# A change to a kernel

A Trainium2 kernel in raw Bass. Each change is traced through the code before it is run; then its result is given, and at the end why.

## The inputs

The reference program's inputs, by name, type and shape:

~~~text
x: float32 [3125, 48]
src: int32 [53125]
dst: int32 [53125]
edge_attr_40: float32 [53125, 40]
edge_weight: float32 [53125]
node_type_119: int32 [3125]
node_vec: float32 [3125]
L0_gnn_timestep: float32 [1]
L0_gnn_Wtm: float32 [128, 128]
L0_gnn_btm: float32 [128]
L0_gnn_W_in: float32 [48, 144]
L0_gnn_b_in: float32 [144]
L0_gnn_g_in: float32 [144]
L0_gnn_be_in: float32 [144]
L0_gnn_Wt1: float32 [128, 432]
L0_gnn_bt1: float32 [432]
L0_gnn_Wc1: float32 [144, 432]
L0_gnn_bc1: float32 [432]
L0_gnn_g1: float32 [432]
L0_gnn_be1: float32 [432]
L0_gnn_Wt2: float32 [128, 144]
L0_gnn_bt2: float32 [144]
L0_gnn_Wc2: float32 [432, 144]
L0_gnn_bc2: float32 [144]
L0_gnn_g2: float32 [144]
L0_gnn_be2: float32 [144]
L0_gnn_W_out: float32 [144, 48]
L0_gnn_b_out: float32 [48]
L0_gnn_g_out: float32 [48]
L0_gnn_be_out: float32 [48]
L1_gnn_W_self1: float32 [48, 48]
L1_gnn_W_neigh1: float32 [48, 48]
L1_gnn_b1: float32 [48]
L1_gnn_W_self2: float32 [48, 48]
L1_gnn_W_neigh2: float32 [48, 48]
L1_gnn_b2: float32 [48]
L3_gnn_W1: float32 [48, 40]
L3_gnn_b1: float32 [48]
L3_gnn_W2: float32 [48, 48]
L3_gnn_b2: float32 [48]
L3_gnn_emb: float32 [119, 32]
L3_gnn_adaptW: float32 [32, 32]
L3_gnn_gamma: float32 [48]
L3_gnn_beta: float32 [48]
~~~

## The kernel

This version passes the check below. Parts that the changes do not touch are left out, as marked.

~~~python
from contextlib import ExitStack
import numpy as np
import concourse.bass as bass
from concourse import mybir
F32 = mybir.dt.float32
F16 = mybir.dt.float16
I32 = mybir.dt.int32
ALU = mybir.AluOpType
ACT = mybir.ActivationFunctionType
AX = mybir.AxisListType.X
N, E, C, RBF, NEL, GD = 3125, 53125, 48, 40, 119, 32
P = 128
NT = -(-N // P)
NP = NT * P
# ... lines 15 to 19 left out
WIN = 16
NWIN = -(-N // WIN)
NC = NWIN * WIN
CODE = 64
WCH = 4
NCHUNK = 4 * (-(-E // 512))
EP = NCHUNK * P
NB = NCHUNK // 4
QT = [6, 6, 6, 7]
QCOL = [0, 768, 1536, 2304]
QW = [768, 768, 768, NC - 2304]
# ... lines 31 to 42 left out
def build(nc, d, out):
    with ExitStack() as ctx:
        def sb(name, shape, dt):
            return ctx.enter_context(nc.sbuf_tensor(name, shape, dt))
        def sem(name):
            return ctx.enter_context(nc.semaphore(name))
        adj = sb("adj", [P, NT, NC], F16)
        big = sb("big", [P, 3600], F32)
        H = sb("H", [P, 7200], F16)
        S = sb("S", [P, 3, SW], F32)
        X = sb("X", [P, NT, C], F32)
        dinv_q = sb("dinv_q", [P, QMAX], F32)
        wreg = sb("wreg", [P, 1296], F32)
        bnst = sb("bnst", [P, M2, 8, 6], F32)
        mv = sb("mv", [P, M2, 2], F32)
        dinv = sb("dinv", [P, NT], F32)
        rdeg = sb("rdeg", [P, NT], F32)
        nvec = sb("nvec", [P, NT], F32)
        rtot = sb("rtot", [P, NT], F32)
        stat = sb("stat", [P, 2, NT], F32)
        sq = sb("sq", [P, C3], F32)
        comb = sb("comb", [P, C], F32)
        pidx = sb("pidx", [P, 1], F32)
        half = sb("half", [P, 1], F32)
        cols = sb("cols", [P, 31], F32)
# ... lines 68 to 74 stand in the diff
        TN1_d = nc.dram_tensor("emb_nodes", [NP, GD], F32, kind="Internal").ap()
        HV_d = nc.dram_tensor("hv_nodes", [NP, HROW], F32, kind="Internal").ap()
        DI_d = nc.dram_tensor("dinv_row", [NP], F32, kind="Internal").ap()
        R2_d = nc.dram_tensor("relu2", [R2, M2, NC], F32, kind="Internal").ap()
        R3_d = nc.dram_tensor("relu3", [R3, M3, NC], F32, kind="Internal").ap()
        ID_d = nc.dram_tensor("identity", [P, P], F16, kind="Internal").ap()
        bigC3 = big[:, :].rearrange("p (t f) -> p t f", f=C3)
        hA = big[:, 0:1200].rearrange("p (t f) -> p t f", f=C)
        hT = big[:, 1200:2400].rearrange("p (t f) -> p t f", f=C)
        hY = big[:, 2400:3600].rearrange("p (t f) -> p t f", f=C)
        H1 = H[:, 0:2400].rearrange("p (t g h f) -> p t g h f", g=1, h=2, f=C)
        H3 = H[:, :].rearrange("p (t g h f) -> p t g h f", g=3, h=2, f=C)
        Hf = H[:, :].bitcast(F32)
        HfC3 = Hf.rearrange("p (t f) -> p t f", f=C3)
# ... lines 89 to 97 stand in the diff
        embT = wreg[0:GD, 704:704 + NEL]
        adaT = wreg[0:GD, 824:824 + GD]
        tt12 = wreg[0:NEL, 856:856 + 64]
# ... lines 101 to 104 left out
        ident16 = wreg[:, 1040:1104].bitcast(F16)
        iota16 = wreg[:, 1104:1168].bitcast(F16)
        dst_i = big[:, 0:NCHUNK].bitcast(I32)
        src_i = big[:, NCHUNK:2 * NCHUNK].bitcast(I32)
        dst_f = big[:, 2 * NCHUNK:3 * NCHUNK]
        hi_f = big[:, 3 * NCHUNK:4 * NCHUNK]
# ... lines 111 to 119 stand in the diff
        ones1 = big[:, 3500:3501]
        mov = H[:, 0:3200].rearrange("p (b k n) -> p b k n", b=2, k=WCH)
        sta = H[:, 3200:4224].rearrange("p (b k n) -> p b k n", b=2, k=WCH)
        iota_w = H[:, 4224:4624]
        cmp_w = Hf[0:104, 2320:2320 + NWIN * 4].rearrange("p (g w) -> p g w", g=4)
        attr = Sflat[0:RBF, 0:1024].rearrange("p (b e) -> p b e", b=2)
        silu = Sflat[0:C + 1, 1024:2048].rearrange("p (b e) -> p b e", b=2)
        ones16 = H[:, 4624:4626]
        degrow = big[0:1, 0:NC]
        af = adj[:, :, :].rearrange("p a b -> p (a b)").bitcast(F32)
        iota_n = adj[:, 0, :]
        ohn = adj[:, 1:9, :].rearrange("p (b k) n -> p b k n", b=2)
        o0 = 9 * NC // 2
        ldst = af[:, o0:o0 + NCHUNK].bitcast(I32)
        lsrc_i = af[:, o0 + NCHUNK:o0 + 2 * NCHUNK].bitcast(I32)
        lsrc = af[:, o0 + 2 * NCHUNK:o0 + 3 * NCHUNK]
        lcw = af[:, o0 + 3 * NCHUNK:o0 + 4 * NCHUNK]
# ... lines 137 to 158 left out
        names = """in_small in_edges in_types in_x in_cw tables_tt tables_T t_onehot t_mm t_evac tn_stored
            consts ones_row c0_cmp c0_sum c0_ready keys_prep dve_step act_step pool_step
            t_emb t_mm1 t_rel t_mm2 bias_ready t_r
            key_ready onehots_built win_done win_evac
            attr_in0 attr_in1 z_done silu_done gate_done g_evac gstored0 gstored1 cw_ready
            pool_passed deg_h deg_mm deg_row deg_tr deg_col dinv_stored dinv_in
            var_ready std_ready h_scaled h_hi h_res h_ready spmm_done spmm_evac
            n1_done n1_evac nq_done nq_evac fe_done fe_evac r_stored bn_read
# ... lines 167 to 173 stand in the diff
        class Chain:
            def __init__(self, eng, semaphore):
# ... lines 176 to 180 left out
        block = ctx.enter_context(nc.Block())
        GCN_FEATURE = (1, 2)
# ... lines 183 to 188 stand in the diff
                eng.wait_ge(s["n1_done"], sum(QT[:q + 1]))
            elif i in GCN_FEATURE:
# ... lines 191 to 193 left out
        def bc(ap, n):
            return ap.broadcast_to(n)
        @block.sync
        def _(sp):
            def pb(name, n=P):
                return d[name][None, :].broadcast_to([n, d[name].shape[0]])
            small = [(wtm, d["Wtm"]), (wt1, d["Wt1"]), (wt2, d["Wt2"]), (embT, d["embT"]), (adaT, d["adaT"]),
                     (tt12[:, 0:GD], d["emb"]), (w1t[:, 0:C], d["W1T"]), (w2b[0:C, :], d["W2T"]),
                     (w2b[C:C + 1, :], d["b2"][None, :]), (b1c, d["b1"][:, None]),
                     (col("btm"), d["btm"][:, None]), (col("freq"), d["freq"][:, None]),
                     (col("tstep"), d["timestep"][None, :].broadcast_to([P, 1])), (nvec[:, :], d["node_vec"])]
# ... lines 205 to 210 stand in the diff
            sp.dma_start(X[:, :, :], d["x"].rearrange("(t p) f -> p t f", p=P)).then_inc(s["in_x"], 16)
            sp.wait_ge(s["ident_ready"], 1)
            sp.dma_start(ID_d, ident16).then_inc(s["ident_kept"], 16)
# ... lines 214 to 223 stand in the diff
                sp.dma_start(attr[:, par, :], d["edge_attr"][:, bass.ds(b * 512, 512)]).then_inc(s[f"attr_in{par}"], 16)
# ... lines 225 to 235 stand in the diff
            w = wreg
            for o, i in ((w[0:C, 0:C3], d["W_in"]), (w[C:C2P, 0:C3], d["W_in"]), (w[:, C3:2 * C3], pb("b_in")),
# ... lines 238 to 251 left out
            def ring_tiles(i, dram, rows, m):
                for t in range(NT):
# ... lines 254 to 257 left out
                    slot = Sflat[0:rows, (t % 4) * 512:(t % 4) * 512 + m * P].rearrange("p (m n) -> p m n", m=m)
                    sp.dma_start(slot[:, :, 0:wd], dram[:, :, P * t:P * t + wd]).then_inc(s[f"ring{t % 4}"], 16)
# ... lines 260 to 290 left out
            sp.wait_ge(s["ident_kept"], 16)
# ... lines 292 to 295 left out
            sp.dma_start(ldst, d["dst"]).then_inc(s["late_in"], 16)
            sp.dma_start(lsrc_i, d["src"]).then_inc(s["late_in"], 16)
            sp.dma_start(lcw, d["edge_weight"]).then_inc(s["late_in"], 16)
            sp.wait_ge(s["hv_ready"], 1)
            sp.dma_start(HV_d[:, 0:C].rearrange("(t p) f -> p t f", p=P), hT).then_inc(s["hv_stored"], 16)
            sp.wait_ge(s["e1_st0"], 16 * NB)
            sp.wait_ge(s["e1_st1"], 16 * NB)
            def load_late(b, par):
                sp.wait_ge(s["l_msg"], b + 1)
                sp.dma_start(lg[:, par, :, :].rearrange("p k f -> p (k f)"), G_d[bass.ds(b, 1), :, :].rearrange("o p f -> (o p) f")).then_inc(s[f"l_in{par}"], 16)
                sp.dma_start(le[:, par, :, :].rearrange("p k f -> p (k f)"), E1_d[bass.ds(b, 1), :, :].rearrange("o p f -> (o p) f")).then_inc(s[f"l_in{par}"], 16)
            with sp.Fori(0, NB // 2) as i:
# ... lines 308 to 315 left out
        def _(pool):
            g = nc.gpsimd
# ... lines 318 to 360 stand in the diff
            pool.wait_ge(s["late_in"], 48)
# ... lines 362 to 368 stand in the diff
                                         in_offset=bass.IndirectOffsetOnAxis(ap=lix[:, par, k:k + 1], axis=0)).then_inc(s[f"l_got{par}"], 16)
            with pool.Fori(0, NB // 2) as i:
                gather_dst(i * 2, 0)
                gather_dst(i * 2 + 1, 1)
        @block.vector
# ... lines 374 to 380 stand in the diff
            step(v.tensor_scalar(half[:, :], pidx[:, :], float(C), 1.0 / LOW - 1.0, ALU.is_ge, ALU.mult))
            step(v.tensor_scalar(half[:, :], half[:, :], 1.0, None, ALU.add))
            step(v.tensor_scalar(sq[:, 0:C], iota16[:, 0:C], pidx[:, 0:1], None, ALU.is_equal))
            step(v.tensor_scalar(sq[:, C:C + 1], pidx[:, :], -float(C), None, ALU.add))
            step(v.tensor_scalar(comb[:, :], iota16[:, 0:C], sq[:, C:C + 1], None, ALU.is_equal))
            step(v.tensor_tensor(comb[:, :], comb[:, :], sq[:, 0:C], ALU.add))
            step(v.tensor_scalar(comb[:, :], comb[:, :], half[:, 0:1], None, ALU.mult))
            v.tensor_scalar(ident16, iota16, pidx[:, 0:1], None, ALU.is_equal).then_inc(s["ident_ready"], 1)
# ... lines 389 to 392 left out
            step(v.tensor_scalar(ph, pidx[:, :], 64.0, float(np.pi / 2), ALU.is_ge, ALU.mult))
            step(v.tensor_tensor(kk, ang, ph, ALU.add))
            step(v.tensor_scalar(kk, kk, float(1 / (2 * np.pi)), 12582912.0, ALU.mult, ALU.add))
# ... lines 396 to 412 left out
            v.tensor_copy(tt12[:, GD:2 * GD], ps[0:NEL, 2, 0:GD]).then_inc(s["tables_tt"], 1)
            dve.wait_ge(s["in_types"], 16)
            v.tensor_scalar(onehot_t[0:NEL, :], typ[0:NEL, :], pidx[0:NEL, 0:1], None, ALU.is_equal).then_inc(s["t_onehot"], 1)
            for j in range(4):
                n = min(8, NT - 8 * j)
# ... lines 418 to 424 stand in the diff
            for k in range(4):
                v.tensor_scalar(cmp_w[:, k, :], wtab[0:104, :], last_f[:, k:k + 1], None, ALU.is_gt).then_inc(s["c0_cmp"], 1)
            dve.wait_ge(s["c0_sum"], 1)
            step(v.tensor_scalar(c0f, ps[0:1, 3, 0:NWIN], float(NCHUNK - WCH), None, ALU.min))
            v.tensor_copy(c0i, c0f).then_inc(s["c0_ready"], 1)
            step(v.tensor_copy(dst_f, dst_i))
            step(v.tensor_scalar(dst_i, src_i, 7, 6, ALU.arith_shift_right, ALU.logical_shift_left))
            step(v.tensor_copy(hi_f, dst_i))
            step(v.tensor_scalar(dst_i, src_i, P - 1, None, ALU.bitwise_and))
            v.tensor_copy(lo_f, dst_i).then_inc(s["keys_prep"], 1)
            dve.wait_ge(s["in_cw"], 16)
            def cutoff(wd, k, r, m, act_at):
# ... lines 437 to 441 left out
                step(v.tensor_scalar(r, r, float(-np.pi / 6), float(np.pi / 2), ALU.mult, ALU.add))
# ... lines 443 to 446 left out
                step(v.tensor_tensor(wd, r, m, ALU.mult))
            dve.wait_ge(s["keys_prep"], 1)
# ... lines 449 to 476 stand in the diff
                for t in range(NT):
                    wd = min(P, NC - P * t)
                    i = v.tensor_tensor(adj[0:wd, t, P * t:P * t + wd], adj[0:wd, t, P * t:P * t + wd], ident16[0:wd, 0:wd], op)
# ... lines 480 to 489 stand in the diff
            dve.wait_ge(s["deg_tr"], 1)
            step(v.memset(stat[:, 1, :], 1.0))
# ... lines 492 to 503 left out
            step(v.memset(Sflat[:, :], 0.0))
            def layernorm(out_h, tmp, gamma=None, beta=None, src=None):
                src = X[:, :, :] if src is None else src
# ... lines 507 to 518 left out
            def split(val, hview, scale=None):
                k = nsplit[0] = nsplit[0] + 1
                shape = list(val.shape)
                if scale is None:
                    dve.sem_inc(s["h_scaled"], 1)
                else:
                    v.tensor_tensor(val, val, bc(scale[:, :].unsqueeze(2), shape), ALU.mult).then_inc(s["h_scaled"], 1)
                    dve.wait_ge(s["h_scaled"], k)
                dve.wait_ge(s["h_hi"], k)
                if hview.shape[2] == 1:
                    v.tensor_tensor(val, val, hview[:, :, 0, 0, :], ALU.subtract).then_inc(s["h_res"], 1)
# ... lines 530 to 535 left out
            def bn_nodes(k, val, F, gB, bB):
                dve.wait_ge(s["bn_mm"], 2 * k + 1)
                step(v.tensor_scalar(sq[:, 0:F], ps[:, 4, 0:F], 1.0 / N, None, ALU.mult))
                v.tensor_tensor(val, val, bc(sq[:, 0:F].unsqueeze(1), [P, NT, F]), ALU.subtract).then_inc(s["bn_cent"], 1)
# ... lines 540 to 543 left out
                dve.sem_inc(s["var_ready"], 1)
# ... lines 545 to 550 left out
                dve.sem_inc(s["bn_aff"], 1)
# ... lines 552 to 566 left out
            def feature_conv(i, rows, m):
                for q in range(4):
                    for gi in range(3):
# ... lines 570 to 575 left out
                        bank = 2 * (u % 2)
# ... lines 577 to 590 left out
            def fold(i, rows, m, F, gc, bc_, win):
# ... lines 592 to 613 left out
                dst = bigC3 if F == C3 else hA
                for t in range(NT):
                    dve.wait_ge(s["cv_done"], NT * (i - 1) + t + 1)
                    v.tensor_tensor(dst[:, t, :], ps[:, 4 + t % 4, 0:F], wreg[:, m * F:(m + 1) * F], ALU.add).then_inc(s["cv_evac"], 1)
# ... lines 618 to 630 left out
            v.memset(Sflat[:, :], 0.0).then_inc(s["w1_ready"], 1)
            def node_quarters(i, fn):
                for q in range(4):
# ... lines 634 to 637 left out
                    dve.sem_inc(s["nq_evac"], 1)
# ... lines 639 to 646 left out
            dve.sem_inc(s["adj_noi"], 1)
# ... lines 648 to 650 left out
            dve.sem_inc(s["w1_ready"], 1)
            def self_term(layer, bB):
                for j in range(7):
# ... lines 654 to 656 left out
                    v.tensor_copy(Sflat[0:C, (k % 2) * 512:(k % 2) * 512 + n * P], ps[0:C, 4 + k % 2, 0:n * P]).then_inc(s["tr_evac"], 1)
                    dve.wait_ge(s["self_done"], k + 1)
                    v.tensor_tensor(hY[:, 4 * j:4 * j + n, :], ps[:, 6 + k % 2, 0:n * C].rearrange("p (t f) -> p t f", f=C),
                                    bc(bB.unsqueeze(1), [P, n, C]), ALU.add).then_inc(s["self_evac"], 1)
                dve.wait_ge(s["self_evac"], 7 * layer + 7)
            def sage(dst, relu):
                def fn(p_, t0, n):
                    a = hT[:, t0:t0 + n, :]
                    step(v.tensor_tensor(a, p_, bc(rdeg[:, t0:t0 + n].unsqueeze(2), [P, n, C]), ALU.mult))
                    step(v.tensor_tensor(a, a, hY[:, t0:t0 + n, :], ALU.add))
                    if relu:
                        step(v.tensor_scalar(dst[:, t0:t0 + n, :], a, 0.0, None, ALU.max))
                    else:
                        step(v.tensor_tensor(dst[:, t0:t0 + n, :], dst[:, t0:t0 + n, :], a, ALU.add))
                return fn
            layernorm(hA, hT)
            dve.sem_inc(s["ln_x"], 1)
            self_term(0, wreg[:, 2 * C:3 * C])
            split(hA, H1)
            step(v.memset(Sflat[:, :], 0.0))
            dve.sem_inc(s["padz"], 1)
            node_quarters(4, sage(hA, True))
            dve.sem_inc(s["ln_x"], 1)
            self_term(1, wreg[:, 5 * C:6 * C])
            split(hA, H1)
# ... lines 682 to 691 stand in the diff
            step(v.tensor_copy(nv[:, :, 1], nvec[:, :]))
            step(v.tensor_tensor(stat[:, 0, :], nvec[:, :], nv[:, :, 1], ALU.subtract))
            step(v.tensor_scalar(nv[:, :, 2], stat[:, 0, :], LOW, None, ALU.mult))
            dve.sem_inc(s["tot_in"], 1)
            dve.wait_ge(s["tot_mm"], 1)
            tr3 = big[0:4, 1200:1200 + NC] if False else Sflat[0:4, 0:SC * 384]
            for c in range(6):
                ins = v.tensor_copy(Sflat[0:4, c * SCW:(c + 1) * SCW], ps[0:4, c, 0:SCW])
# ... lines 700 to 712 left out
            diagonal(ALU.add).then_inc(s["adj_t"], 1)
            step(v.memset(Sflat[:, :], 0.0))
            dve.sem_inc(s["padz"], 1)
# ... lines 716 to 729 left out
            v.tensor_tensor(hT, hA, bc(nvec[:, :].unsqueeze(2), [P, NT, C]), ALU.mult).then_inc(s["hv_ready"], 1)
# ... lines 731 to 735 left out
            dve.sem_inc(s["l_msg"], 2)
            dve.sem_inc(s["l_res"], 2)
            base = step.n
            def message(b, par, first):
# ... lines 740 to 749 left out
                v.tensor_tensor(la[:, par, :], la[:, par, :], lcw[:, bass.ds(b * 4, 4)], ALU.mult).then_inc(s["dve_step"], 1)
                dve.wait_ge(s["dve_step"], n0 + 3)
                v.tensor_tensor(lm[:, par, :, :], lg[:, par, :, :], bc(la[:, par, :].unsqueeze(2), [P, 4, C]), ALU.add).then_inc(s["dve_step"], 1)
# ... lines 753 to 757 left out
                v.tensor_tensor(lm[:, par, :, :], lm[:, par, :, :], lmh[:, par, :, 0, :], ALU.subtract).then_inc(s["l_res"], 1)
# ... lines 759 to 779 left out
        def _(act):
            a = nc.scalar
            act.sem_inc(s["silu_done"], 2)
            act.sem_inc(s["win_evac"], 2)
# ... lines 784 to 786 left out
            a.activation(Sflat[:, NCHUNK:2 * NCHUNK], Sflat[:, NCHUNK:2 * NCHUNK], ACT.Sin).then_inc(s["t_emb"], 1)
            act.wait_ge(s["padz"], 1)
            def evac_window(w, par):
                act.wait_ge(s["win_done"], w + 3)
                a.activation(adj[:, :, bass.ds(w * WIN, WIN)], ps[:, par, 0:NT * WIN].rearrange("p (s x) -> p s x", x=WIN),
                             ACT.Copy).then_inc(s["win_evac"], 1)
# ... lines 793 to 823 left out
            def evac_quarters(i):
                for q in range(4):
# ... lines 826 to 829 left out
                    bank, hw = 2 * (u % 2), QW[q] // 2
                    a.activation(S[0:C2P, q % 2, 0:QW[q]].rearrange("p (c w) -> p c w", c=2), ps[0:C2P, bank:bank + 2, 0:hw],
                                 ACT.Copy).then_inc(s["spmm_evac"], 1)
# ... lines 833 to 868 left out
            evac_quarters(4)
            split(hA, H1)
# ... lines 871 to 885 stand in the diff
            evac_quarters(6)
            split(hA, H1)
# ... lines 888 to 891 left out
            def parts(b, par):
                act.wait_ge(s["l_msg"], b + 3)
                act.wait_ge(s["l_mm"], b + 1)
                a.activation(lmh[:, par, :, 0, :], lm[:, par, :, :], ACT.Copy).then_inc(s["l_hi"], 1)
                act.wait_ge(s["l_res"], b + 3)
                a.activation(lmh[:, par, :, 1, :], lm[:, par, :, :], ACT.Copy, scale=LOW).then_inc(s["l_lo"], 1)
            with act.Fori(0, NB // 2) as i:
                parts(i * 2, 0)
                parts(i * 2 + 1, 1)
            act.wait_ge(s["l_mm"], NB + 2)
            for c in range(SC):
                ins = a.activation(aggS[0:C2P, c * SCW:(c + 1) * SCW], ps[0:C2P, c, 0:SCW], ACT.Copy)
            ins = a.activation(aggS[0:C2P, NC:NP], ps[0:C2P, 0, 0:NP - NC], ACT.Copy, scale=0.0).then_inc(s["agg_evac"], 1)
            sqrt_served(NT)
        @block.tensor
        def _(pe):
            mm = nc.tensor.matmul
            for nm, n in (("win_done", 2), ("gate_done", 2), ("l_mm", 2)):
                pe.sem_inc(s[nm], n)
# ... lines 911 to 919 left out
            mm(ps[0:NEL, 2, 0:GD], embT, adaT, start=True, stop=True).then_inc(s["tables_T"], 1)
            pe.wait_ge(s["tables_tt"], 1)
            pe.wait_ge(s["t_onehot"], 1)
            for j in range(4):
                n = min(8, NT - 8 * j)
                for t in range(8 * j, 8 * j + n):
                    ins = mm(ps[:, 4 + j, 64 * (t % 8):64 * (t % 8) + 64], onehot_t[0:NEL, P * t:P * t + P], tt12, start=True, stop=True)
# ... lines 927 to 929 left out
            for k in range(4):
                ins = mm(ps[0:1, 3, 0:NWIN], ones1[0:104, :], cmp_w[:, k, :], start=(k == 0), stop=(k == 3))
            ins.then_inc(s["c0_sum"], 1)
            pe.wait_ge(s["c0_ready"], 1)
# ... lines 934 to 940 stand in the diff
                ins.then_inc(s["win_done"], 1)
            def gate_hidden(b, par):
# ... lines 943 to 951 left out
            with pe.Fori(0, NWIN // 4) as i:
# ... lines 953 to 965 left out
            pe.wait_ge(s["g_evac"], NB + 2)
            pe.wait_ge(s["adj_i"], 1)
# ... lines 968 to 971 left out
            ins.then_inc(s["deg_mm"], 1)
# ... lines 973 to 977 left out
            def spmm(i, q, gi, hview):
# ... lines 979 to 983 left out
                bank, hw = 2 * (u % 2), QW[q] // 2
# ... lines 985 to 1078 left out
            def self_product(layer, wv):
# ... lines 1080 to 1083 left out
                for j in range(7):
# ... lines 1085 to 1092 left out
                    for t in range(n):
                        ins = mm(ps[:, 6 + k % 2, C * t:C * t + C], Sflat[0:C, (k % 2) * 512 + t * P:(k % 2) * 512 + t * P + P], wv, start=True, stop=True)
                    ins.then_inc(s["self_done"], 1)
            pe.wait_ge(s["adj_noi"], 1)
            self_product(0, wreg[0:C, 0:C])
            node_conv(4, wreg[0:C2P, C:2 * C])
            self_product(1, wreg[0:C, 3 * C:4 * C])
# ... lines 1100 to 1115 stand in the diff
                for c in range(SC):
                    ins = mm(ps[0:4, c, 0:SCW], nv[:, t, :], adj[:, t, c * SCW:(c + 1) * SCW], start=(t == 0), stop=(t == NT - 1))
            ins.then_inc(s["tot_mm"], 1)
            pe.wait_ge(s["tot_in"], 2)
            for t in range(NT):
                wd = min(P, NC - P * t)
                at, done = P * t, 0
                srcs = Sflat[0:4, at:at + wd] if at + wd <= 6 * SCW else dinv_q[0:4, at - 6 * SCW:at - 6 * SCW + wd]
                ins = mm(ps[0:wd, 7, 4 * t:4 * t + 4], srcs, wreg[0:4, 288:292], start=True, stop=True)
            ins.then_inc(s["tot_mm"], 1)
            pe.wait_ge(s["adj_t"], 1)
            node_conv(6, comb[0:C2P, :])
            node_conv(7, comb[0:C2P, :])
            def scatter(b, par, first, last):
# ... lines 1130 to 1171 left out
    ins = {
        "x": xp, "src": by_chunk(arr("src"), NP - 1), "dst": by_chunk(arr("dst"), NP - 1),
        "edge_attr": attr, "edge_weight": by_chunk(arr("edge_weight"), 0.0),
        "node_type": types, "node_vec": by_tile(arr("node_vec")),
        "freq": np.concatenate([freqs, freqs]), "timestep": arr(L0 + "timestep"),
        "Wtm": arr(L0 + "Wtm"), "btm": arr(L0 + "btm"), "W_in": arr(L0 + "W_in"), "b_in": arr(L0 + "b_in"),
# ... lines 1178 to 1187 left out
        ins[nm] = by_block(arr(L0 + nm), M2)
    for nm in ("bc2", "bt2", "g2", "be2"):
        ins[nm] = by_block(arr(L0 + nm), M3)
# ... lines 1191 to 1200 left out
~~~

## The check

Each version is built for the chip and then run in the instruction-level simulator with its race detector on. The run must end, and the outputs must be finite and agree with the reference within bounds. A version can fail by a data race, a semaphore race, a deadlock, NaN or inf, wrong values, a read of memory that it has not written, or a refusal by the build. The simulator fills memory that was never written with NaN and refuses most reads of bytes that still belong to an earlier tile. The race detector takes semaphore waits and drains, with what follows from them, as order. Queue order serves between TensorE's matmuls and transposes, except in the row-tile case below; on another engine it does not order a compute instruction's write after an earlier compute instruction's read, whatever the distance. It also counts as data races, when nothing orders them, two engines on one PSUM bank and 32-partition quadrant, reads included; two matmuls from different row tiles of one tiling mode into one bank and quadrant; and two Pool instructions in which different Q7 cores both read or both write the same 16 partitions, the cores being counted from each operand's start partition. A wait on an engine's compute instruction covers its earlier compute instructions. Most reads of SBUF or PSUM bytes last written under another tensor's name are refused, padding included.

## Change 1, to the kernel above

~~~diff
--- before.py
+++ after.py
@@ -68,7 +68,7 @@
         bias2 = sb("bias2", [P, M2], F32)
         bias3 = sb("bias3", [P, M3], F32)
         e1st = sb("e1st", [P, 2, 2, GD], F32)
-        e1ix = sb("e1ix", [P, 2, 2], I32)
+        e1ix = sb("e1ix", [P, 2, 4], I32)
         ps = ctx.enter_context(nc.psum_tensor("ps", [P, 8, 512], F32))
         G_d = nc.dram_tensor("gate_edges", [NB, P, 4 * C], F32, kind="Internal").ap()
         E1_d = nc.dram_tensor("emb_src_edges", [NB, P, 4 * GD], F32, kind="Internal").ap()
@@ -89,9 +89,10 @@
         Hf1 = Hf[:, 0:1200].rearrange("p (t f) -> p t f", f=C)
         rst = big[:, 0:M2 * QMAX].rearrange("p (m w) -> p m w", w=QMAX)
         Sflat = S[:, :, :].rearrange("p a b -> p (a b)")
-        typ = big[:, 0:NP].bitcast(I32)
-        onehot_t = Hf[:, 0:NP]
-        tn = Sflat[:, 0:NT * 64].rearrange("p (t f) -> p t f", f=64)
+        early = adj[:, :, :].rearrange("p a b -> p (a b)").bitcast(F32)
+        typ = early[:, 0:NP].bitcast(I32)
+        onehot_t = early[:, NP:2 * NP]
+        tn = early[:, 2 * NP:2 * NP + NT * 64].rearrange("p (t f) -> p t f", f=64)
         wtm = wreg[:, 0:128]
         wt1 = wreg[:, 128:560]
         wt2 = wreg[:, 560:704]
@@ -111,9 +112,9 @@
         lo_f = big[:, 4 * NCHUNK:5 * NCHUNK]
         cw = big[:, 5 * NCHUNK:6 * NCHUNK]
         wtab = big[:, 2496:2496 + NWIN]
-        key = big[:, 2692:2692 + 24].rearrange("p (b t k) -> p b t k", b=2, t=3)
         c0i = big[0:1, 2716:2716 + NWIN].bitcast(I32)
         c0f = big[0:1, 2912:2912 + NWIN]
+        key = big[:, 3520:3520 + 48].rearrange("p (b t w k) -> p b t w k", b=2, t=3, w=2)
         gst = big[:, 3108:3108 + 384].rearrange("p (b f) -> p b f", b=2)
         last_i = big[0:104, 3492:3496].bitcast(I32)
         last_f = big[0:104, 3496:3500]
@@ -167,7 +168,7 @@
             bn_in bn_mm bn_cent bn_sq bn_aff
             w0_in w1_in w1_ready w2_in w3_in w4_in w5_in w6_in w7_in fold_t fold_mm fold_w ring0 ring1 ring2 ring3
             cv_done cv_evac tr_done tr_evac self_done self_evac
-            ident_ready ident_kept flip_done flip_evac adj_i adj_noi adj_t e1_in0 e1_in1 e1_got0 e1_got1 e1_st0 e1_st1
+            ident_ready ident_kept flip_done flip_evac flip_cols adj_i adj_noi adj_t e1_in0 e1_in1 e1_got0 e1_got1 e1_st0 e1_st1
             hv_ready hv_stored late_in lcw_ready l_in0 l_in1 l_got0 l_got1 l_msg l_hi l_res l_lo l_oh l_mm
             agg_evac agg_mm tot_in tot_mm out_ready out_done relu_in relu_out padz ln_x""".split()
         s = {n: sem(n) for n in names}
@@ -183,6 +184,8 @@
         GROUPS = [1, 3, 3, 1, 1, 1, 1, 1]
         UNIT0 = [4 * sum(GROUPS[:i]) for i in range(9)]
         NODE_ORDER = {3: 0, 4: 1, 5: 2, 6: 3, 7: 4}
+        FLIPS = [(x, list(range(y, min(y + 4, x + 1)))) for x in range(NT) for y in range(0, x + 1, 4)]
+        FLIP_COLS = [sum(any(y != x for y in ys) for x, ys in FLIPS[:k + 1]) for k in range(len(FLIPS))]
         FE0 = {1: 0, 2: 4 * 2 * M2}
         def quarter_used(eng, i, q):
             if i == 0:
@@ -205,6 +208,10 @@
             for nm, r in (("bc1", R2), ("bt1", R2), ("g1", R2), ("be1", R2),
                           ("bc2", R3), ("bt2", R3), ("g2", R3), ("be2", R3)):
                 small.append((col(nm, r), d[nm]))
+            sp.dma_start(dst_i, d["dst"]).then_inc(s["in_edges"], 16)
+            sp.dma_start(src_i, d["src"]).then_inc(s["in_edges"], 16)
+            sp.dma_start(last_i, d["dst"][P - 1:P, :].rearrange("o (p g) -> (o p) g", g=4)).then_inc(s["in_edges"], 16)
+            sp.dma_start(cw, d["edge_weight"]).then_inc(s["in_cw"], 16)
             for o, i in small:
                 sp.dma_start(o, i).then_inc(s["in_small"], 16)
             sp.dma_start(typ[0:NEL, :], d["node_type"][None, :].broadcast_to([NEL, NP])).then_inc(s["in_types"], 16)
@@ -214,10 +221,6 @@
             sp.wait_ge(s["t_evac"], 4)
             sp.dma_start(TN1_d.rearrange("(t p) f -> p t f", p=P), tn[:, :, 0:GD]).then_inc(s["tn_stored"], 16)
             sp.dma_start(HV_d[:, C:HROW].rearrange("(t p) f -> p t f", p=P), tn[:, :, GD:2 * GD]).then_inc(s["tn_stored"], 16)
-            sp.dma_start(dst_i, d["dst"]).then_inc(s["in_edges"], 16)
-            sp.dma_start(src_i, d["src"]).then_inc(s["in_edges"], 16)
-            sp.dma_start(last_i, d["dst"][P - 1:P, :].rearrange("o (p g) -> (o p) g", g=4)).then_inc(s["in_edges"], 16)
-            sp.dma_start(cw, d["edge_weight"]).then_inc(s["in_cw"], 16)
             sp.wait_ge(s["padz"], 1)
             def load_attr(b, par):
                 sp.wait_ge(s["silu_done"], b + 1)
@@ -225,11 +228,15 @@
             def store_gate(b, par):
                 sp.wait_ge(s["g_evac"], b + 3)
                 sp.dma_start(G_d[bass.ds(b, 1), :, :].rearrange("o p f -> (o p) f"), gst[:, par, :]).then_inc(s[f"gstored{par}"], 16)
-            with sp.Fori(0, NB // 2) as i:
-                load_attr(i * 2, 0)
-                load_attr(i * 2 + 1, 1)
+            load_attr(0, 0)
+            load_attr(1, 1)
+            with sp.Fori(0, NB // 2 - 1) as i:
+                load_attr(i * 2 + 2, 0)
+                load_attr(i * 2 + 3, 1)
                 store_gate(i * 2, 0)
                 store_gate(i * 2 + 1, 1)
+            store_gate(NB - 2, 0)
+            store_gate(NB - 1, 1)
             sp.wait_ge(s["deg_tr"], 1)
             sp.wait_ge(s["gstored0"], 16 * (NB // 2))
             sp.wait_ge(s["gstored1"], 16 * (NB // 2))
@@ -318,43 +325,64 @@
             step = Chain(pool, s["pool_step"])
             g.iota(pidx[:, :], [[0, 1]], base=0, channel_multiplier=1, allow_small_or_imprecise_dtypes=True).then_inc(s["consts"], 1)
             g.iota(iota16, [[1, P]], base=0, channel_multiplier=0, allow_small_or_imprecise_dtypes=True).then_inc(s["consts"], 1)
-            pool.wait_ge(s["t_evac"], 4)
             g.iota(iota_w, [[CODE, NT], [1, WIN]], base=0, channel_multiplier=0, allow_small_or_imprecise_dtypes=True).then_inc(s["consts"], 1)
             g.iota(wtab, [[WIN, NWIN]], base=0, channel_multiplier=0, allow_small_or_imprecise_dtypes=True).then_inc(s["consts"], 1)
             pool.wait_ge(s["consts"], 4)
             pool.wait_ge(s["keys_prep"], 1)
             pool.wait_ge(s["c0_ready"], 1)
-            def window_keys(w, par):
+            def pair_keys(pair, slot):
+                w = pair * 2
                 pool.wait_ge(s["onehots_built"], w + 1)
-                c0 = pool.value_load(c0i[0:1, bass.ds(w, 1)], min_val=0, max_val=NCHUNK - WCH)
-                g.tensor_tensor(key[:, par, 1, :], dst_f[:, bass.ds(c0, WCH)], bc(wtab[:, bass.ds(w, 1)], [P, WCH]),
-                                ALU.subtract).then_inc(s["pool_step"], 1)
-                g.tensor_copy(key[:, par, 2, :], lo_f[:, bass.ds(c0, WCH)])
-                pool.wait_ge(s["pool_step"], w * 2 + 1)
+                c0 = [pool.value_load(c0i[0:1, bass.ds(w + j, 1)], min_val=0, max_val=NCHUNK - WCH) for j in range(2)]
+                for j in range(2):
+                    g.tensor_copy(key[:, slot, 2, j, :], lo_f[:, bass.ds(c0[j], WCH)])
+                    ins = g.tensor_tensor(key[:, slot, 1, j, :], dst_f[:, bass.ds(c0[j], WCH)],
+                                          bc(wtab[:, bass.ds(w + j, 1)], [P, WCH]), ALU.subtract)
+                ins.then_inc(s["pool_step"], 1)
+                pool.wait_ge(s["pool_step"], w + 1)
                 pool.sem_inc(s["pool_passed"], 1)
-                g.tensor_scalar(key[:, par, 1, :], key[:, par, 1, :], float(WIN), -1.0, ALU.min, ALU.max).then_inc(s["pool_step"], 1)
-                pool.wait_ge(s["pool_step"], w * 2 + 2)
-                g.tensor_tensor(key[:, par, 0, :], key[:, par, 1, :], hi_f[:, bass.ds(c0, WCH)], ALU.add).then_inc(s["key_ready"], 1)
-            with pool.Fori(0, NWIN // 2) as i:
-                window_keys(i * 2, 0)
-                window_keys(i * 2 + 1, 1)
-            def gather_src(b, par):
-                turn = (b - par) * 8
-                pool.wait_ge(s[f"e1_st{par}"], turn)
-                pool.dma_start(e1ix[:, par, :], d["src"][:, bass.ds(b * 2, 2)]).then_inc(s[f"e1_in{par}"], 16)
-                pool.wait_ge(s[f"e1_in{par}"], turn + 16)
+                g.tensor_scalar(key[:, slot, 1, :, :], key[:, slot, 1, :, :], float(WIN), -1.0, ALU.min, ALU.max).then_inc(s["pool_step"], 1)
+                pool.wait_ge(s["pool_step"], w + 2)
+                for j in range(2):
+                    ins = g.tensor_tensor(key[:, slot, 0, j, :], key[:, slot, 1, j, :], hi_f[:, bass.ds(c0[j], WCH)], ALU.add)
+                ins.then_inc(s["key_ready"], 1)
+            with pool.Fori(0, NWIN // 4) as i:
+                pair_keys(i * 2, 0)
+                pair_keys(i * 2 + 1, 1)
+            def load_sources(b, par):
+                pool.dma_start(e1ix[:, par, :], d["src"][:, bass.ds(b * 4, 4)]).then_inc(s[f"e1_in{par}"], 16)
+            def gather_half(b, par, h, turn):
+                if turn is not None:
+                    pool.wait_ge(s[f"e1_st{h}"], turn)
+                    pool.sem_inc(s["pool_passed"], 1)
+                for k in range(2):
+                    g.indirect_dma_start(out=e1st[:, h, k, :], out_offset=None, in_=TN1_d,
+                                         in_offset=bass.IndirectOffsetOnAxis(ap=e1ix[:, par, 2 * h + k:2 * h + k + 1], axis=0)).then_inc(s[f"e1_got{h}"], 16)
+            def store_half(b, h, turn):
+                pool.wait_ge(s[f"e1_got{h}"], turn)
+                pool.dma_start(E1_d[bass.ds(b, 1), :, 2 * GD * h:2 * GD * h + 2 * GD].rearrange("o p f -> (o p) f"),
+                               e1st[:, h, :, :].rearrange("p k f -> p (k f)")).then_inc(s[f"e1_st{h}"], 16)
+            def gather_batch(i, par, more=True):
+                b = i * 2 + par
+                pool.wait_ge(s[f"e1_in{par}"], i * 16 + 16)
                 pool.sem_inc(s["pool_passed"], 1)
-                for k in range(2):
-                    g.indirect_dma_start(out=e1st[:, par, k, :], out_offset=None, in_=TN1_d,
-                                         in_offset=bass.IndirectOffsetOnAxis(ap=e1ix[:, par, k:k + 1], axis=0)).then_inc(s[f"e1_got{par}"], 16)
+                first = isinstance(b, int) and b == 0
+                gather_half(b, par, 0, None if first else b * 16)
+                gather_half(b, par, 1, None if first else b * 16)
+                store_half(b, 0, b * 32 + 32)
+                store_half(b, 1, b * 32 + 32)
+                if more:
+                    load_sources(b + 2, par)
             pool.wait_ge(s["tn_stored"], 32)
-            with pool.Fori(0, NB) as i:
-                gather_src(i * 2, 0)
-                gather_src(i * 2 + 1, 1)
-                for par in range(2):
-                    pool.wait_ge(s[f"e1_got{par}"], i * 32 + 32)
-                    pool.dma_start(E1_d[bass.ds(i, 1), :, 2 * GD * par:2 * GD * par + 2 * GD].rearrange("o p f -> (o p) f"),
-                                   e1st[:, par, :, :].rearrange("p k f -> p (k f)")).then_inc(s[f"e1_st{par}"], 16)
+            load_sources(0, 0)
+            load_sources(1, 1)
+            gather_batch(0, 0)
+            gather_batch(0, 1)
+            with pool.Fori(1, NB // 2 - 1) as i:
+                gather_batch(i, 0)
+                gather_batch(i, 1)
+            gather_batch(NB // 2 - 1, 0, more=False)
+            gather_batch(NB // 2 - 1, 1, more=False)
             pool.wait_ge(s["nq_evac"], 20)
             g.iota(iota_n, [[1, NC]], base=-(NC // 2), channel_multiplier=0, allow_small_or_imprecise_dtypes=True).then_inc(s["consts"], 1)
             pool.wait_ge(s["hv_stored"], 16)
@@ -362,7 +390,7 @@
             def gather_dst(b, par):
                 pool.wait_ge(s["l_msg"], b + 1)
                 g.tensor_copy(lix[:, par, :], ldst[:, bass.ds(b * 4, 4)]).then_inc(s["pool_step"], 1)
-                pool.wait_ge(s["pool_step"], b + (2 * NWIN + 1))
+                pool.wait_ge(s["pool_step"], b + (NWIN + 1))
                 pool.sem_inc(s["pool_passed"], 1)
                 for k in range(4):
                     g.indirect_dma_start(out=lh[:, par, k, :], out_offset=None, in_=HV_d,
@@ -374,7 +402,7 @@
         def _(dve):
             v = nc.vector
             step = Chain(dve, s["dve_step"])
-            dve.sem_inc(s["onehots_built"], 2)
+            dve.sem_inc(s["onehots_built"], 3)
             dve.sem_inc(s["g_evac"], 2)
             step(v.memset(w1t[:, C:P], 0.0))
             dve.wait_ge(s["consts"], 2)
@@ -418,7 +446,6 @@
                 dve.wait_ge(s["t_mm"], j + 1)
                 v.tensor_copy(tn[:, 8 * j:8 * j + n, :], ps[:, 4 + j, 0:64 * n].rearrange("p (t f) -> p t f", f=64)).then_inc(s["t_evac"], 1)
             dve.wait_ge(s["in_edges"], 48)
-            dve.wait_ge(s["t_evac"], 4)
             step(v.tensor_copy(last_f, last_i))
             v.memset(ones1, 1.0).then_inc(s["ones_row"], 1)
             dve.wait_ge(s["consts"], 4)
@@ -449,28 +476,36 @@
             dve.wait_ge(s["tn_stored"], 32)
             cutoff(cw, Sflat[:, 0:NCHUNK], Sflat[:, NCHUNK:2 * NCHUNK], Sflat[:, 2 * NCHUNK:3 * NCHUNK], 2)
             v.memset(silu[:, :, :], 1.0).then_inc(s["padz"], 1)
-            def window_onehots(w, par):
-                dve.wait_ge(s["key_ready"], w + 1)
+            def window_onehots(pair, slot, half_):
+                w, par = pair * 2 + half_, half_
+                if half_ == 0:
+                    dve.wait_ge(s["key_ready"], pair + 1)
                 dve.wait_ge(s["win_done"], w + 1)
                 for k in range(WCH):
-                    v.tensor_scalar(mov[:, par, k, :], iota_w, key[:, par, 0, k:k + 1], None, ALU.is_equal)
-                    last = v.tensor_scalar(sta[:, par, k, :], iota16, key[:, par, 2, k:k + 1], None, ALU.is_equal)
+                    v.tensor_scalar(mov[:, par, k, :], iota_w, key[:, slot, 0, half_, k:k + 1], None, ALU.is_equal)
+                    last = v.tensor_scalar(sta[:, par, k, :], iota16, key[:, slot, 2, half_, k:k + 1], None, ALU.is_equal)
                 last.then_inc(s["onehots_built"], 1)
-            def gate_out(b, par):
+            def gate_out(b, par, turn):
                 dve.wait_ge(s["gate_done"], b + 3)
-                dve.wait_ge(s[f"gstored{par}"], (b - par) * 8)
+                if not (isinstance(turn, int) and turn == 0):
+                    dve.wait_ge(s[f"gstored{par}"], turn * 16)
                 v.tensor_tensor(gst[:, par, :].rearrange("p (k f) -> p k f", k=4), ps[:, 4 + par, 0:4 * C].rearrange("p (k f) -> p k f", k=4),
                                 bc(cw[:, bass.ds(b * 4, 4)].unsqueeze(2), [P, 4, C]), ALU.mult).then_inc(s["g_evac"], 1)
-            with dve.Fori(0, NWIN // 4) as i:
-                window_onehots(i * 4, 0)
-                window_onehots(i * 4 + 1, 1)
-                gate_out(i * 2, 0)
-                window_onehots(i * 4 + 2, 0)
-                window_onehots(i * 4 + 3, 1)
-                gate_out(i * 2 + 1, 1)
+            def windows_and_gates(i):
+                window_onehots(i * 2, 0, 0)
+                window_onehots(i * 2, 0, 1)
+                if not isinstance(i, int):
+                    gate_out(i * 2 - 1, 1, i - 1)
+                window_onehots(i * 2 + 1, 1, 0)
+                window_onehots(i * 2 + 1, 1, 1)
+                gate_out(i * 2, 0, i)
+            windows_and_gates(0)
+            with dve.Fori(1, NWIN // 4) as i:
+                windows_and_gates(i)
+            gate_out(2 * (NWIN // 4) - 1, 1, NWIN // 4 - 1)
             with dve.Fori(NWIN // 4, NB // 2) as i:
-                gate_out(i * 2, 0)
-                gate_out(i * 2 + 1, 1)
+                gate_out(i * 2, 0, i)
+                gate_out(i * 2 + 1, 1, i)
             dve.wait_ge(s["win_evac"], NWIN + 2)
             def diagonal(op):
                 last = NC - P * (NT - 1)
@@ -480,10 +515,9 @@
                 return i
             diagonal(ALU.add).then_inc(s["adj_i"], 1)
             v.memset(ones16, 1.0).then_inc(s["deg_h"], 1)
+            dve.wait_ge(s["deg_mm"], 1)
             dve.wait_ge(s["gstored0"], 16 * (NB // 2))
             dve.wait_ge(s["gstored1"], 16 * (NB // 2))
-            dve.wait_ge(s["deg_mm"], 1)
-            dve.wait_ge(s["key_ready"], NWIN)
             for c in range(SC):
                 i = v.tensor_copy(degrow[:, c * SCW:(c + 1) * SCW], ps[0:1, c, 0:SCW])
             i.then_inc(s["deg_row"], 1)
@@ -682,10 +716,16 @@
             step(v.memset(Sflat[:, :], 0.0))
             dve.sem_inc(s["padz"], 1)
             node_quarters(5, sage(X, False))
-            FL = [(a, b) for a in range(NT) for b in range(a + 1)]
             layernorm(hA, hT)
-            dve.wait_ge(s["flip_evac"], len(FL))
-            v.tensor_copy(H[:, 0:P], bc(ones16[:, 0:1], [P, P])) if False else None
+            for k, (x, ys) in enumerate(FLIPS):
+                dve.wait_ge(s["flip_done"], k + 1)
+                ys = [y for y in ys if y != x]
+                if not ys:
+                    continue
+                n, wx = len(ys), min(P, NC - P * x)
+                src_ = ps[:, 4 + k % 4, 0:n * 64].bitcast(F16).rearrange("p (j c) -> p j c", j=n)[:, :, 0:wx]
+                v.tensor_copy(adj[:, ys[0]:ys[0] + n, P * x:P * x + wx], src_).then_inc(s["flip_cols"], 1)
+            dve.wait_ge(s["flip_cols"], FLIP_COLS[-1])
             step(v.memset(H[:, 0:4], 1.0))
             nv = H[:, 8:8 + 4 * NT].rearrange("p (t k) -> p t k", k=4)
             step(v.memset(H[:, 8:8 + 4 * NT], 1.0))
@@ -871,15 +911,12 @@
             act.wait_ge(s["padz"], 3)
             evac_quarters(5)
             sqrt_served(NT)
-            FL = [(x, y) for x in range(NT) for y in range(x + 1)]
-            for k, (x, y) in enumerate(FL):
+            for k, (x, ys) in enumerate(FLIPS):
                 act.wait_ge(s["flip_done"], k + 1)
-                bank = 4 + k % 4
-                wx, wy = min(P, NC - P * x), min(P, NC - P * y)
-                pb_ = ps[:, bank, 0:P].bitcast(F16)
-                if x != y:
-                    a.activation(adj[0:wx, x, P * y:P * y + wy], pb_[0:wx, 0:wy], ACT.Copy)
-                a.activation(adj[0:wy, y, P * x:P * x + wx], pb_[0:wy, P:P + wx], ACT.Copy).then_inc(s["flip_evac"], 1)
+                wx = min(P, NC - P * x)
+                w = min(P * len(ys), NC - P * ys[0])
+                a.activation(adj[0:wx, x, P * ys[0]:P * ys[0] + w], ps[0:wx, k % 4, 0:256].bitcast(F16)[:, 0:w],
+                             ACT.Copy).then_inc(s["flip_evac"], 1)
             sqrt_served(NT)
             split(hA, H1)
             act.wait_ge(s["padz"], 4)
@@ -934,7 +971,7 @@
             pe.wait_ge(s["bias_ready"], 1)
             pe.wait_ge(s["t_evac"], 4)
             def window(w, par):
-                pe.wait_ge(s["onehots_built"], w + 3)
+                pe.wait_ge(s["onehots_built"], w + 4)
                 pe.wait_ge(s["win_evac"], w + 1)
                 for k in range(WCH):
                     ins = mm(ps[:, par, 0:NT * WIN], sta[:, par, k, :], mov[:, par, k, :], start=(k == 0), stop=(k == WCH - 1))
@@ -1100,16 +1137,20 @@
             node_conv(5, wreg[0:C2P, 4 * C:5 * C])
             pe.wait_ge(s["nq_evac"], 12)
             id16 = ident16
-            FL = [(x, y) for x in range(NT) for y in range(x + 1)]
-            for k, (x, y) in enumerate(FL):
+            for k, (x, ys) in enumerate(FLIPS):
                 if k >= 4:
                     pe.wait_ge(s["flip_evac"], k - 3)
-                bank = 4 + k % 4
-                wx, wy = min(P, NC - P * x), min(P, NC - P * y)
-                pb_ = ps[:, bank, 0:P].bitcast(F16)
-                if x != y:
-                    nc.tensor.transpose(pb_[0:wx, 0:P], adj[:, y, P * x:P * x + wx], id16)
-                nc.tensor.transpose(pb_[0:wy, P:2 * P], adj[:, x, P * y:P * y + wy], id16).then_inc(s["flip_done"], 1)
+                    if FLIP_COLS[k - 4]:
+                        pe.wait_ge(s["flip_cols"], FLIP_COLS[k - 4])
+                wx = min(P, NC - P * x)
+                rows_ = ps[:, k % 4, 0:256].bitcast(F16)
+                cols_ = ps[:, 4 + k % 4, 0:256].bitcast(F16)
+                for j, y in enumerate(ys):
+                    if y != x:
+                        nc.tensor.transpose(cols_[:, P * j:P * j + P], adj[:, x, P * y:P * y + P], id16)
+                    ins = nc.tensor.transpose(rows_[0:wx, P * j:P * j + P], adj[:, y, P * x:P * x + wx], id16)
+                ins.then_inc(s["flip_done"], 1)
+            pe.wait_ge(s["flip_evac"], len(FLIPS))
             pe.wait_ge(s["tot_in"], 1)
             nv = H[:, 8:8 + 4 * NT].rearrange("p (t k) -> p t k", k=4)
             for t in range(NT):
~~~

### Trace

1. Hunks in order.
- `e1ix` grows to [P,2,4].
- `typ`, `onehot_t` and `tn` move from big, H and S into `early`, the F32 view of `adj`.
- `key` moves to big 3520:3568 and gains a window axis.
- Semaphore `flip_cols` is added, with the lists `FLIPS` and `FLIP_COLS`.
- The edge loads move to the front of the sync queue.
- The attr loads run one pair ahead of the gate stores.
- Pool loses its `t_evac` wait, builds keys by window pair, and gathers sources by whole batch.
- `pool_step` offset becomes NWIN+1; `onehots_built` starts at 3, and PE waits w+4.
- DVE drops a `t_evac` and a `key_ready` wait, and defers odd `gate_out` calls.
- Flips use PSUM banks 0-3 (rows, ACT) and 4-7 (columns, DVE).

2. Sizes: NT=25, NP=3200, NWIN=196, NC=3136, NCHUNK=416, NB=104. `adj` in F32 has 25*3136/2 = 39200 columns. `typ` takes 0:3200, `onehot_t` 3200:6400, `tn` 6400:8000. All fit and are disjoint. All bytes carry the name `adj`.

3. Can ACT's `evac_window` overwrite these while they are read? It waits `win_done` w+3, which needs PE window 0, after DVE's `onehots_built`. Before that, DVE runs `dve.wait_ge(s["tn_stored"], 32)`, so both DMAs have read `tn`. PE's reads of `onehot_t` precede its window matmuls, and DVE's read of `typ` precedes `t_onehot`. The chain covers all three.

4. Early edge loads write big 0:832, 2080:2496 and 3492:3496. `typ` no longer occupies big 0:3200. DVE reads them behind `in_edges` 48 and `in_cw` 16, with three and one DMAs counted. Pool's iotas now write H 4224:4624 and big 2496:2692 at once. `mov` ends at 3200, `sta` at 4224, and the old reader `onehot_t` has left H. `consts` reaches 4 from one engine in queue order, so DVE's wait for 2 means the first two iotas. The temporaries of lines 389 to 412 are not printed.

5. Does `key` at 3520:3568 collide? `gst` ends at 3492, `last_f` at 3500, and `ones1` is 3500. `degrow` ends at 3136, and big holds 3600. There is no overlap with these.

6. Key slots: pair p waits `onehots_built` 2p+1. With the initial 3, pair 0 (1) and pair 1 (3) pass. Pair 2 needs 5, so windows 0 and 1 are built, the readers of slot 0. Pair 97 needs 195, so 192 windows (0..191) are built, which covers pair 95 with windows 190 and 191. `pool_step` waits are 2p+1 and 2p+2, with two increments per pair. The total is 196 = NWIN, so `b + (NWIN + 1)` fits `gather_dst`. DVE waits `key_ready` pair+1, raised by the last Pool op, which covers the earlier copies. Half 1 uses the same pair. PE's w+4 = 3 + (w+1) is exact. The Pool operands all start at partition 0, `value_load`'s single row included.

7. The removed wait `key_ready >= NWIN` guarded `degrow` over `dst_f`, `hi_f`, `lo_f`, `wtab` and `c0i`. The last DVE pair already waited `key_ready` 98, the final Pool increment. `degrow` also overlaps `gst` at 3108:3136; both `gstored` waits still precede the copy, only behind `deg_mm`.

8. Gate order on DVE: W0 W1 W2 W3 G0, then W4 W5 G1 W6 W7 G2, up to i=48 with G95 and G96, then G97, then 98..103. That is 104 in order. Turns: b=2i-1 waits `gstored1` 16(i-1), which is exactly the earlier odd stores. G97 uses 48, and the tail pairs use i. At i=1 the odd turn is 0, which is trivially met.

9. Can the delay of G1 deadlock? W4 and W5 need `win_done` 5 and 6, i.e. windows 2 and 3, and PE issues those without needing G1. Sync loads batches 2 and 3 before storing 0 and 1, waiting `silu_done` 3 and 4 (silu 0 and 1), which depend on attr 0 and 1, already loaded. The last loop trip, i=50, loads 102 and 103, and the final stores are 102 and 103. PE lines 953 to 965 are unseen. The old sync order supplied attr 2i+2 only after both gates of trip i had been stored, so PE cannot have required it earlier. No cycle shows in the printed lines.

10. Source gather. Batch 0 waits `e1_in0` 16, gathers both halves without a store wait, then waits `e1_got0` 32 and `e1_got1` 32, stores, and loads batch 2 into `e1ix[:,0]`. All four gathers that read those indices are complete by then. Batch 1 waits `e1_st0` 16. Batch 50 (i=25) waits `e1_in0` 416 (26 loads), `e1_st` 800 and `e1_got` 1632. The loop reaches b=101 and its loads reach 103. The last batch waits `e1_in1` 832 = 52*16 and `e1_got` 103*32+32. Total `e1_st` is 16*104, what sync waits for. Columns 4b+2h+k match E1's half h, as before.

11. Does each DMA semaphore carry unordered increments? Two gathers share `e1_got`, but the wait takes the full 32. The next store on `e1_st` is issued only after the previous is waited for, and `e1_in` likewise has one load in flight per parity. The Trainium skill's caution on partial counts of shared DMA semaphores does not bite.

12. Flips: 91 groups. x=0 gives [0]; x=5 gives [0..3] and [4,5]; x=24 gives six fours and [24]. Row output [wx,128] comes from `adj[:, y, x cols]`, and ACT writes it to `adj[0:wx, x, ...]`. For x=24, wx=64, and group [24] has w=64. Column output is [128,128] with y<x, so y is always a full tile. DVE copies columns 0:wx into `adj[:, ys, x cols]`. For [4,5] with x=5, n=1 and bank columns 0:64 are read, exactly j=0. Every slot read was transposed first. Diagonal blocks go by ACT alone, so the two writers are disjoint, and groups touch disjoint block pairs.

13. Operands: fp16 reads of PSUM by ACT and DVE are legal at element alignment. The transposes write unit-step even runs of 2-byte elements, which the Trainium skill's PSUM page gives as landing in place, with no accumulation involved.

14. PSUM reuse: PE group k waits `flip_evac` k-3, covering ACT group k-4. It also waits `FLIP_COLS[k-4]`, covering DVE's reads. At k=4 the groups were x=0,1,2,3; FLIP_COLS[0]=0 skips only group 0, which writes no column bank. At k=90 ACT needs 87. ACT and DVE hold separate banks.

15. Banks 0-3 are newly used by flips. Were ACT's conv-5 evacuations finished? PE waits `nq_evac` 12, the twelfth node quarter. DVE's evacuation follows a PE product of the S data ACT wrote from banks 0-3. The intermediate wait lines are partly unprinted, but it is the waits along this data dependence that carry the order.

16. DVE no longer waits `flip_evac`. Its H memsets follow `flip_done` of every group, hence PE's earlier H reads. Its later `diagonal(ALU.add)` touches ACT's blocks, after `tot_mm` 1. PE reaches that only past `pe.wait_ge(s["flip_evac"], len(FLIPS))`. PE sees DVE's blocks through `tot_in`, raised after `flip_cols` is complete. Banks 0-6 are free by the same two waits.

17. Cycle check: DVE's layernorm before its flips needs ACT's sqrt, served before ACT's flip loop. PE may stall on `flip_cols` meanwhile, but ACT does not need PE for that sqrt. It closes.

18. Space: `adj` 156800, big and H 14400 each, X 4800, wreg 5184. S depends on unseen SW, so the total cannot be formed, and growth is 16 bytes per partition.

19. Weighing: no fault was found. The riskiest new access is DVE writing adjacency columns while ACT writes rows, with banks 0-3 reused. Inside the loop it is closed by the `flip_evac` k-3 wait and `pe.wait_ge(s["flip_cols"], FLIP_COLS[k - 4])`, at the entry by `nq_evac` 12, and after the loop by the final `flip_evac` wait and `tot_in`. What remains is unseen users of the moved names. The forecast is a pass.

Verdict before the run: it passes the check (chance of passing: 84 in 100).

### Result

The version passed the check.

## Why change 1 passed

A near version failed with a data race:

~~~text
RaceCondition: Single-core race (core 0)
WRITE(big) without proper synchronization with prior op READ(big) that updates gstored0 to 832, but this WRITE only waited on gstored0 >= 816. The prior op is SDMA packets on HWDGE queue of SP (qSPDynamicHW) engines 0,1,2,3,4,5,6,7,8,9,10,11,12,13,14,15 (#237 on engine 0).
Prior Instruction I-116 :  SP DMACopy out=[dt.float32@gate_edges_set:R[SP_tmp_114][[192, 128], [1, 192]], R64[SP_bcreg1_lo:SP_bcreg1_hi]] in=[dt.float32@big_set+3108:[[3600, 128], [1, 192]], R64[SP_bcreg1_lo:SP_bcreg1_hi]] queue=qSPDynamicHW mode=Copy oob_is_err=True cce_op=AluOpType.bypass single_packet=False ant_dge_precooked=True  update:S[gstored0]+=16
[cut]
~~~

From that version to this one (the hunks that bear on the fault; 9 others are left out):

~~~diff
--- before.py
+++ after.py
@@ -511,4 +517,6 @@
             v.memset(ones16, 1.0).then_inc(s["deg_h"], 1)
             dve.wait_ge(s["deg_mm"], 1)
+            dve.wait_ge(s["gstored0"], 16 * (NB // 2))
+            dve.wait_ge(s["gstored1"], 16 * (NB // 2))
             for c in range(SC):
                 i = v.tensor_copy(degrow[:, c * SCW:(c + 1) * SCW], ps[0:1, c, 0:SCW])
~~~

`degrow` is `big[0:1, 0:NC]` with NC = 3136, and `gst` starts at column 3108 of the same tensor. The DVE copies that fill `degrow` therefore overwrite partition 0 of columns 3108:3136, which the last parity-0 gate store reads.

The DVE's last parity-0 gate, batch 102, waits only for `gstored0` 51 × 16 = 816, because it must free the slot of batch 100. The store of batch 102 brings the semaphore to 832. `deg_mm` follows TensorE work and says nothing about that DMA.

What keeps the copies behind the read are the two waits `dve.wait_ge(s["gstored0"], 16 * (NB // 2))` and its `gstored1` twin, with NB = 104, so 832. The change moves them below `deg_mm` but still ahead of the `degrow` loop.

The near version lacks both at that place. Its message names a write of `big` that waited only for 816, against the SP copy from `big_set+3108` that raises `gstored0` to 832. The rule comes from the message and from the DMA page: on the DMA's own semaphore, only the full completion count shows that the DMA is finished with those bytes. The message does not name the write instruction; that it is a `degrow` copy is likely, from the overlap and the count.

The trace in hindsight. The forecast was right. Step 7 decided it: it found that `degrow` overlaps `gst` at 3108:3136 and that both `gstored` waits still precede the copy. Step 19 ranked the flips as the riskiest access instead, while the near version's run broke at the overlap of step 7. Steps 9 and 15 leaned partly on left-out TensorE lines, and step 4 left the temporaries of lines 389 to 412 open. The pass settles these for the checker: no deadlock, no race and no wrong values there. The chip was not run.

To carry over. When waits on DMA stores are moved or merged, check every later write to aliased columns against the final store's full count, since a double-buffer wait covers only the store before the last one on that slot.
